# A change to a kernel

A Trainium2 kernel in raw Bass. Each change is traced through the code before it is run; then its result is given, and at the end why.

## The inputs

From the reference program:

~~~python
kernel_name = 'mk_xattn_ffn_d1_seqx_r4_a5bc08'
~~~

The reference program's inputs, by name, type and shape:

~~~text
x: float32 [8, 256, 256]
ctx_1024: float32 [8, 77, 256]
mask_Bx1xSxS2_ik1: int32 [8, 1, 256, 77]
L0_xattn_Wq: float32 [256, 256]
L0_xattn_bq: float32 [256]
L0_xattn_Wk: float32 [256, 256]
L0_xattn_bk: float32 [256]
L0_xattn_Wv: float32 [256, 256]
L0_xattn_bv: float32 [256]
L0_xattn_Wo: float32 [256, 256]
L0_xattn_bo: float32 [256]
L0_ffn_w_router: float32 [16, 256]
L0_ffn_gate_up_proj: float32 [16, 256, 1024]
L0_ffn_down_proj: float32 [16, 512, 256]
L0_ffn_w_gate: float32 [512, 256]
L0_ffn_w_up: float32 [512, 256]
L0_ffn_w_down: float32 [256, 512]
~~~

## The kernel

This version passes the check below. Parts that the changes do not touch are left out, as marked.

~~~python
from contextlib import ExitStack
import concourse.bass as bass
from concourse import mybir
F32 = mybir.dt.float32
F16 = mybir.dt.float16
BF16 = mybir.dt.bfloat16
I32 = mybir.dt.int32
ALU = mybir.AluOpType
ACT = mybir.ActivationFunctionType
AX_X = mybir.AxisListType.X
P = 128
# ... lines 12 to 19 stand in the diff
    B, S, D = x.shape
    K = ctxT.shape[3]
    DC = D // P
    QT = S // P
    T = B * S
    NTT = T // P
    H = 16
    HD = D // H
# ... lines 28 to 35 stand in the diff
    FC = FF // P
    NT = NTT + E - 1
    UB = QT * H // HU
    UT = UB // QT
    NE = B - EARLY
    R = B - NE
    assert UB == 8 and DC == 2 and QT == 2 and E == 16 and NTT == 16 and FC == 4 and B == 8
    ctx = ExitStack()
    with ctx:
        def sb(name, shape, dt=F32):
            return ctx.enter_context(nc.sbuf_tensor(name, shape, dt))
        def sem(name):
            return ctx.enter_context(nc.semaphore(name))
        slots_in = nc.dram_tensor("slots_in", [NT * P, D + 1], F32, kind="Internal").ap()
        base = nc.dram_tensor("base", [T, D], F32, kind="Internal").ap()
        ps = ctx.enter_context(nc.psum_tensor("ps", [P, 8, 512], F32))
        bank_s, bank_pt, bank_o, bank_f, bank_m = (0, 1), (2, 3), 4, 5, (6, 7)
        bank_g, bank_u, bank_d, bank_x = (0, 1), (2, 3), (4, 5), (6, 7)
        bank_x2 = (bank_m[0], *bank_pt)
        bank_cnt, bank_l = 4, 5
        ident = sb("ident", [P, P])
        ones = sb("ones", [P, P])
        before = sb("before", [P, P])
# ... lines 59 to 65 stand in the diff
        rank_rev = sb("rank_rev", [P, E])
        tile_lo = sb("tile_lo", [P, NTT])
        tile_no = sb("tile_no", [1, NT])
        w_qkvo = sb("w_qkvo", [P, 4, DC, D])
        b_qk = sb("b_qk", [P, 2, DC])
        bq_scaled = sb("bq_scaled", [P, DC])
        b_vo = sb("b_vo", [P, 2, D])
        w_r = sb("w_r", [P, DC, E])
        w_gu = sb("w_gu", [P, DC, 2 * FF])
        w_d = sb("w_d", [P, FC, D])
        x_in = [sb(f"x_in{s}", [P, QT, D]) for s in range(2)]
        ctx_in = [sb(f"ctx_in{s}", [P, DC, K]) for s in range(2)]
        mask_in = [sb(f"mask_in{s}", [P, QT, K], I32) for s in range(2)]
        cap = [sb(f"cap{s}", [P, QT, K]) for s in range(2)]
        seen = sb("seen", [P, QT, K])
# ... lines 81 to 83 left out
        rstd = sb("rstd", [P, QT])
        xn = sb("xn", [P, QT, D])
        xnT = sb("xnT", [P, DC, S])
        qT = [sb(f"qT{s}", [P, DC, S]) for s in range(2)]
# ... lines 88 to 103 stand in the diff
        mvb = sb("mvb", [P, QT, 2])
        var_eps2 = sb("var_eps2", [P, QT])
        rstd2 = sb("rstd2", [P, QT])
        xn2_now = [sb(f"xn2_now{s}", [P, QT, D]) for s in range(2)]
        xn2 = sb("xn2", [P, NTT, D + 1])
# ... lines 109 to 132 left out
        gated = [sb(f"gated{s}", [P, S]) for s in range(2)]
        act_g = [sb(f"act_g{s}", [P, 512]) for s in range(2)]
        hT = [sb(f"hT{s}", [P, FC, S]) for s in range(2)]
        w_e = [sb(f"w_e{s}", [P, DC * 2 * FF + FC * D]) for s in range(NBUF)]
        xs = [sb(f"xs{s}", [P, D + 1]) for s in range(NBUF)]
        token = [sb(f"token{s}", [P, 1], I32) for s in range(NBUF)]
        xsT = [qT[s][:, 0, :].rearrange("p (c n) -> p c n", c=DC) for s in range(2)]
        ys = [qT[s][:, 1, :] for s in range(2)]
        xb = [attT[:, s, :] for s in range(2)]
        w_attn_in, w_attn_rest_in, w_ffn_in = sem("w_attn_in"), sem("w_attn_rest_in"), sem("w_ffn_in")
        in_ready = [sem(f"in_ready{s}") for s in range(2)]
# ... lines 144 to 157 stand in the diff
        xs_ready, cnt_psum, slot_ready, tile_e_ready = sem("xs_ready"), sem("cnt_psum"), sem("slot_ready"), sem("tile_e_ready")
        zero_ready, slots_zeroed, scattered = sem("zero_ready"), sem("slots_zeroed"), sem("scattered")
        gu_psum, silu_done, h_ready, d_psum, shared_added = sem("gu_psum"), sem("silu_done"), sem("h_ready"), sem("d_psum"), sem("shared_added")
        early_psum, early_tanh, early_gated, early_h, early_down, early_added = (sem(n) for n in (
            "early_psum", "early_tanh", "early_gated", "early_h", "early_down", "early_added"))
        xn2_kept, score_ready = sem("xn2_kept"), sem("score_ready")
        we_in = [sem(f"we_in{s}") for s in range(NBUF)]
        xs_in = [sem(f"xs_in{s}") for s in range(NBUF)]
        xsT_psum, xsT_out, egu_psum, esilu_done = sem("xsT_psum"), sem("xsT_out"), sem("egu_psum"), sem("esilu_done")
        eh_ready, ed_psum, ys_ready = sem("eh_ready"), sem("ed_psum"), sem("ys_ready")
        ys_out = [sem(f"ys_out{s}") for s in range(2)]
        xb_in = [sem(f"xb_in{s}") for s in range(2)]
        token_ready, base_stored, xb_init = sem("token_ready"), sem("base_stored"), sem("xb_init")
        parted = [sem(f"parted{i}") for i in range(2)]
        block = ctx.enter_context(nc.Block())
        def batches(eng, body):
            for n in range(EARLY):
                body(n // 2, n % 2, n)
            with eng.Fori(1, B // 2 - 1) as i:
# ... lines 177 to 179 left out
        def unit_at(q, s, k):
            if k >= 0:
                return q, s, k
            return (q, 0, k + UB) if s else (q - 1, 1, k + UB)
# ... lines 184 to 192 left out
        def _(sp):
# ... lines 194 to 201 left out
            sp.dma_start(b_vo[:, :, :], vobias.rearrange("(o a) d -> o a d", o=1).to_broadcast([P, 2, D])).then_inc(w_attn_in, 16)
# ... lines 203 to 208 left out
            sp.dma_start(slots_in.rearrange("(j p) d -> p j d", p=P),
                         no_token[:, :].rearrange("p (o d) -> p o d", o=1).to_broadcast([P, NT, D + 1])).then_inc(slots_zeroed, 16)
# ... lines 211 to 230 left out
            def store_base(g):
                if g < NE:
                    sp.wait_ge(early_added, g + 1)
                else:
                    sp.wait_ge(shared_added, g + 1 - NE)
# ... lines 236 to 253 left out
        def _(pool):
            pool.memset(no_token[:, 0:D], 0.0).then_inc(zero_ready, 1)
            pool.iota(no_token[:, D:D + 1], pattern=[[0, 1]], base=T, channel_multiplier=1,
                      allow_small_or_imprecise_dtypes=True).then_inc(zero_ready, 1)
            pool.iota(xn2[:, :, D], pattern=[[P, NTT]], base=0, channel_multiplier=1,
                      allow_small_or_imprecise_dtypes=True).then_inc(zero_ready, 1)
            pool.memset(ident[:, :], 0.0).then_inc(const_base, 1)
            pool.memset(ones[:, :], 1.0).then_inc(const_base, 1)
            pool.memset(neghalf[:, :], -0.5).then_inc(const_ready, 1)
            pool.wait_ge(const_base, 2)
            pool.affine_select(out=ident[:, :], in_=ident[:, :], compare_op=ALU.not_equal, fill=1.0,
                               base=0, pattern=[[-1, P]], channel_multiplier=1).then_inc(const_ready, 1)
            pool.affine_select(out=before[:, :], in_=ones[:, :], compare_op=ALU.is_gt, fill=0.0,
                               base=0, pattern=[[1, P]], channel_multiplier=-1).then_inc(const_ready, 1)
            pool.affine_select(out=headblk[:, :], in_=ones[:, 0:HC], compare_op=ALU.is_ge, fill=0.0,
                               base=0, pattern=[[-HD, HC]], channel_multiplier=1).then_inc(const_base, 1)
            pool.wait_ge(const_base, 3)
            pool.affine_select(out=headblk[:, :], in_=headblk[:, :], compare_op=ALU.is_gt, fill=0.0,
                               base=HD, pattern=[[HD, HC]], channel_multiplier=-1).then_inc(const_ready, 1)
            pool.iota(rank_rev[:, :], pattern=[[-1, E]], base=E, channel_multiplier=0,
                      allow_small_or_imprecise_dtypes=True).then_inc(const_ready, 1)
            pool.iota(tile_lo[:, :], pattern=[[P, NTT]], base=0, channel_multiplier=0,
                      allow_small_or_imprecise_dtypes=True).then_inc(const_ready, 1)
# ... lines 277 to 290 stand in the diff
                pool.tensor_tensor(rstd[:, :], var_eps[:, :], neghalf[:, 0:QT], ALU.pow).then_inc(rstd_ready, 1)
            def rstd_second(q, s):
                pool.wait_ge(ve2_ready, 2 * q + (s + 1))
                pool.tensor_tensor(rstd2[:, :], var_eps2[:, :], neghalf[:, 0:QT], ALU.pow).then_inc(rstd2_ready, 1)
            def keep_residual(q, s):
                b = 2 * q + s
                pool.tensor_tensor(x1[:, bass.ds(QT * b, QT), :], x_in[s][:, :, :],
                                   b_vo[:, 1:2, :].to_broadcast([P, QT, D]), ALU.add).then_inc(xres_ready, 1)
            def spread_keys(q, s, c):
                b = 2 * q + s
                if c == 0:
                    pool.wait_ge(kv_out, DC * (b + 1))
# ... lines 303 to 334 stand in the diff
                    if k == 0 and n != B - 1:
# ... lines 336 to 360 stand in the diff
            pool.wait_ge(slots_zeroed, 16)
            pool.wait_ge(xs_ready, NTT)
            for t in range(NTT):
                pool.indirect_dma_start(slots_in, bass.IndirectOffsetOnAxis(ap=slot[:, t:t + 1], axis=0),
                                        xn2[:, t, :], None).then_inc(scattered, 16)
            tokens = out.rearrange("b s d -> (b s) d")
            def apart(i, j):
                if not isinstance(j, int) or j > 0:
                    pool.wait_ge(parted[i], j)
                pool.tensor_tensor(pool_carrier[:, i:i + 1], neghalf[0:1, 0:1], neghalf[0:1, 0:1], ALU.add).then_inc(parted[i], 1)
            def gather_base(j, s):
                pool.wait_ge(token_ready, j + 1)
                apart(0, j)
                pool.wait_ge(base_stored, 16 * B)
                pool.indirect_dma_start(xb[s % 2][:, :], None, base, bass.IndirectOffsetOnAxis(ap=token[s][:, 0:1], axis=0),
                                        bounds_check=T - 1, oob_is_err=False).then_inc(xb_in[s % 2], 16)
            def combine(q, s, j):
                if j is None or j < NT - 1:
# ... lines 379 to 391 left out
        def _(pe):
            def project_kv(q, s):
# ... lines 394 to 397 left out
                for k in range(DC):
                    mm = pe.matmul(ps[0:K, bank_m[0], 2 * K:2 * K + D], ctx_in[s][:, k, :], w_qkvo[:, 2, k, :],
                                   start=(k == 0), stop=(k == DC - 1))
                mm.then_inc(kv_psum, 1)
            def transpose_xn(q, s):
                b = 2 * q + s
                pe.wait_ge(xn_ready, 2 * (b + 1))
                for c in range(DC):
                    for t in range(QT):
                        mm = pe.transpose(ps[:, bank_m[1], c * S + t * P:c * S + (t + 1) * P],
                                          xn[:, t, c * P:(c + 1) * P], ident[:, :])
                mm.then_inc(xnT_psum, 1)
            def project_q(q, s):
                b = 2 * q + s
                pe.wait_ge(val_ready, b + 1)
                pe.wait_ge(xnT_out, b + 1)
                for c in range(DC):
                    for k in range(DC):
                        mm = pe.matmul(ps[:, bank_m[0], c * S:(c + 1) * S], w_qkvo[:, 0, k, c * P:(c + 1) * P],
                                       xnT[:, k, :], start=(k == 0), stop=(k == DC - 1))
                mm.then_inc(q_psum, 1)
            def score_pair(q, s, k, started):
                b = 2 * q + s
                t, c = k // UT, (k // 2) % DC
# ... lines 422 to 424 left out
                if started:
                    pe.wait_ge(s_masked, UB * b + k)
                for g in range(2):
                    half = slice(g * HALF, (g + 1) * HALF)
                    pe.matmul(ps[:, bank_s[g], 0:HU * K], qT[s][half, c, t * P:(t + 1) * P],
                              kblk[s][half, c, :, :].rearrange("p h k -> p (h k)"),
# ... lines 431 to 470 stand in the diff
                                       start=(k == 0), stop=(k == DC - 1))
                mm.then_inc(y_psum, 1)
            def early_transpose(g, ns):
                pe.wait_ge(xn2_ready, QT * (g + 1))
                for c in range(DC):
                    for t in range(QT):
                        mm = pe.transpose(ps[:, bank_f, c * S + t * P:c * S + (t + 1) * P],
                                          xn2_now[ns][:, t, c * P:(c + 1) * P], ident[:, :])
                mm.then_inc(xn2T_psum, 1)
            def early_gate_up(g, m, bank):
                for part in range(2):
                    col = part * FF + m * P
                    for k in range(DC):
                        mm = pe.matmul(ps[:, bank, part * S:(part + 1) * S], w_gu[:, k, col:col + P],
                                       xn2T[:, k, bass.ds(g * S, S)], start=(k == 0), stop=(k == DC - 1))
                mm.then_inc(early_psum, 1)
            def early_down_tile(hs, t):
                for k in range(FC):
                    mm = pe.matmul(ps[:, bank_f, t * D:(t + 1) * D], hT[hs][:, k, t * P:(t + 1) * P], w_d[:, k, :],
                                   start=(k == 0), stop=(k == FC - 1))
                mm.then_inc(early_down, 1)
            def early(q, s, k, last):
# ... lines 493 to 500 left out
                if k == 4:
                    if not last:
                        pe.wait_ge(q_out, DC * (b + 2))
                    early_gate_up(g, 2, bank_m[0])
# ... lines 505 to 510 left out
            def batch(q, s, n):
                b = 2 * q + s
                nq, ns = (q + 1, 0) if s else (q, 1)
                pq, pp = (q, 0) if s else (q - 1, 1)
# ... lines 515 to 522 stand in the diff
                        early_down_tile(1 - s, 1)
                    if k >= T_LAG or n != 0:
                        transpose_prob(*unit_at(q, s, k - T_LAG), n != 0 or k >= T_LAG + 2)
                    if k % 2 == 1 and k < UB - 1:
                        score_pair(q, s, k + 1, True)
                    elif k == UB - 1 and not last:
                        score_pair(nq, ns, 0, True)
                    if k == 3 and shared:
                        early(q, s, 3, last)
                    if k == 0 and not last:
                        pe.wait_ge(in_ready[ns], 48 * (nq + 1))
                        pe.wait_ge(q_out, DC * (b + 1))
                        project_kv(nq, ns)
                    if k == 2 and not last:
                        if n not in (0, 1):
                            pe.wait_ge(x1_added, b - 1)
# ... lines 539 to 552 stand in the diff
                        pe.wait_ge(w_ffn_in, 48)
# ... lines 554 to 560 stand in the diff
            pe.wait_ge(w_attn_rest_in, 16)
            batches(pe, batch)
            q7 = B // 2 - 1
            def router(g):
                pe.wait_ge(xn2T_out, g + 1)
                for t in range(QT * g, QT * (g + 1)):
                    for k in range(DC):
                        mm = pe.matmul(ps[:, bank_l, t * E:(t + 1) * E], xn2T[:, k, t * P:(t + 1) * P], w_r[:, k, :],
                                       start=(k == 0), stop=(k == DC - 1))
                return mm
            def transpose_xn2(g):
                rows = xn2_now[g % 2] if g >= B - 2 else xn2[:, QT * g:QT * (g + 1), :]
                if g >= B - 2:
# ... lines 574 to 576 left out
                for c in range(DC):
                    for t in range(QT):
                        mm = pe.transpose(ps[:, bank_x2[g - NE], c * S + t * P:c * S + (t + 1) * P],
                                          rows[:, t, c * P:(c + 1) * P], ident[:, :])
                mm.then_inc(xn2T_psum, 1)
            def gate_up(g, n, first):
                if not first:
                    pe.wait_ge(h_ready, 2 * g - 1 + n)
                for part, bank in ((0, bank_g[n]), (1, bank_u[n])):
                    for m in range(2):
                        col = part * FF + (2 * n + m) * P
                        for k in range(DC):
                            mm = pe.matmul(ps[:, bank, m * S:(m + 1) * S], w_gu[:, k, col:col + P],
                                           xn2T[:, k, bass.ds((g + NE) * S, S)], start=(k == 0), stop=(k == DC - 1))
                    mm.then_inc(gu_psum, 1)
            def down(g, s, first):
                pe.wait_ge(h_ready, 2 * (g + 1))
                if not first:
                    pe.wait_ge(shared_added, g - 1)
                for t in range(QT):
                    for k in range(FC):
                        mm = pe.matmul(ps[:, bank_d[s], t * D:(t + 1) * D], hT[s][:, k, t * P:(t + 1) * P], w_d[:, k, :],
# ... lines 599 to 616 stand in the diff
            router(B - 1).then_inc(l_psum, 1)
            pe.wait_ge(onehot_ready, 1)
            oh = onehot[:, :, :].rearrange("p t e -> p (t e)")
            pe.matmul(ps[:, bank_cnt, 0:NTT * E], before[:, :], oh, start=True, stop=True)
# ... lines 621 to 629 left out
            def transpose_rows(j, s, xq, first2):
# ... lines 631 to 633 left out
                for c in range(DC):
                    mm = pe.transpose(ps[:, bank_x[s % 2], c * P:(c + 1) * P], xs[s][:, c * P:(c + 1) * P], ident[:, :])
                mm.then_inc(xsT_psum, 1)
            def expert_gate_up(j, s, q, first2):
# ... lines 638 to 641 left out
                for part, bank in ((0, bank_g[s % 2]), (1, bank_u[s % 2])):
                    for m in range(FC):
                        for k in range(DC):
                            col = k * 2 * FF + part * FF + m * P
                            mm = pe.matmul(ps[:, bank, m * P:(m + 1) * P], w_e[s][:, col:col + P], xsT[s % 2][:, k, :],
                                           start=(k == 0), stop=(k == DC - 1))
                    mm.then_inc(egu_psum, 1)
            def expert_down(j, s, first2):
# ... lines 650 to 652 left out
                for k in range(FC):
                    col = DC * 2 * FF + k * D
                    mm = pe.matmul(ps[:, bank_d[s % 2], 0:D], hT[s % 2][:, k, 0:P], w_e[s][:, col:col + D],
                                   start=(k == 0), stop=(k == FC - 1))
                mm.then_inc(ed_psum, 1)
# ... lines 658 to 680 left out
        def _(act):
            def read_xnT(q, s):
                act.wait_ge(xnT_psum, 2 * q + (s + 1))
                act.activation(xnT[:, :, :].rearrange("p c n -> p (c n)"), ps[:, bank_m[1], :], ACT.Copy).then_inc(xnT_out, 1)
            def read_q(q, s):
                act.wait_ge(q_psum, 2 * q + (s + 1))
                for c in range(DC):
# ... lines 688 to 705 stand in the diff
                               ACT.Copy).then_inc(xn2T_out, 1)
            def keep_xn2(q, s):
                act.wait_ge(xn2_ready, 2 * QT * q + QT * (s + 1))
                act.activation(xn2[:, bass.ds(2 * QT * q + QT * s, QT), 0:D], xn2_now[s][:, :, :], ACT.Copy).then_inc(xn2_kept, 1)
            def gate_tanh(g, m, bank):
                act.wait_ge(early_psum, FC * g + (m + 1))
                act.activation(act_g[m % 2][:, 0:S], ps[:, bank, 0:S], ACT.Tanh, scale=0.5).then_inc(early_tanh, 1)
            def batch(q, s, n):
                nq, ns = (q + 1, 0) if s else (q, 1)
                pq, pp = (q, 0) if s else (q - 1, 1)
                g = 2 * q + (s - EARLY)
                shared = n is None or n >= EARLY
                for k in range(UB):
                    if shared:
                        if k == 2:
                            gate_tanh(g, 0, bank_f)
                        if k == 5:
                            gate_tanh(g, 2, bank_m[0])
                        if k == 6:
                            gate_tanh(g, 3, bank_f)
                    exponential(q, s, k)
# ... lines 727 to 733 stand in the diff
                        gate_tanh(g, 1, bank_f)
                    if k == 3 and n != B - 1:
                        read_q(nq, ns)
                    if k == 4 and n != 0:
                        read_attT(pq, pp)
# ... lines 739 to 744 left out
            for k in range(UB, UB + T_LAG):
                read_probT(B // 2 - 1, 1, k - T_LAG, True)
            for g in range(NE, B - 1):
                read_xn2T(g, bank_x2[g - NE])
            read_attT(B // 2 - 1, 1)
            keep_xn2(B // 2 - 1, 0)
            read_xn2T(B - 1, bank_x2[B - 1 - NE])
            keep_xn2(B // 2 - 1, 1)
            act.wait_ge(top_ready, 1)
            act.activation(eneg[:, :], top_l[:, :], ACT.Exp, scale=-1.0).then_inc(eneg_ready, 1)
# ... lines 755 to 761 left out
            act.wait_ge(xn2_kept, B)
            for t in range(NTT):
                act.activation(xn2[:, t, 0:D], xn2[:, t, 0:D], ACT.Identity, scale=score[:, t:t + 1]).then_inc(xs_ready, 1)
# ... lines 765 to 768 left out
            def tile(q, s, known):
# ... lines 770 to 773 left out
                act.activation(token[s][:, :], xs[s][:, D:D + 1], ACT.Copy).then_inc(token_ready, 1)
                act.activation(xsT[s % 2][:, :, :].rearrange("p c n -> p (c n)"), ps[:, bank_x[s % 2], 0:DC * P],
                               ACT.Copy).then_inc(xsT_out, 1)
# ... lines 777 to 785 left out
        def _(dve):
            def apart():
                dve.memset(carrier[:, :], 0.0)
            def ln1_stats(q, s):
# ... lines 790 to 798 left out
                dve.tensor_scalar(var_eps[:, :], mv[:, :, 1], EPS, None, ALU.add).then_inc(ve_ready, 1)
            def ln1_apply(q, s, started):
# ... lines 801 to 804 left out
                for t in range(QT):
                    dve.tensor_scalar(xn[:, t, :], x_in[s][:, t, :], mv[:, t, 0:1], rstd[:, t:t + 1],
                                      ALU.subtract, ALU.mult).then_inc(xn_ready, 1)
            def read_mask(q, s):
                b = 2 * q + s
                dve.tensor_scalar(seen[:, :, :], mask_in[s][:, :, :], 0.0, VISIBLE, ALU.not_equal, ALU.mult).then_inc(seen_ready, 1)
                dve.wait_ge(seen_ready, b + 1)
                dve.tensor_scalar(cap[s][:, :, :], seen[:, :, :], MASKED, None, ALU.add).then_inc(cap_ready, 1)
            def read_kv(q, s, started):
                b = 2 * q + s
                dve.wait_ge(kv_psum, b + 1)
                if started:
                    dve.wait_ge(kblk_ready, DC * b)
                    dve.wait_ge(vals_ready, b)
                for c in range(DC):
                    dve.tensor_scalar(kT[:, c, :], ps[:, bank_m[0], c * K:(c + 1) * K], b_qk[:, 1, c:c + 1], None,
                                      ALU.add).then_inc(kv_out, 1)
                dve.tensor_tensor(val[:, :], ps[0:K, bank_m[0], 2 * K:2 * K + D], b_vo[0:K, 0, :], ALU.add).then_inc(val_ready, 1)
            def mask_scores(q, s, k, started):
                b = 2 * q + s
                u = UB * b + k
                t = k // UT
                if k == 0:
# ... lines 828 to 862 stand in the diff
                dve.wait_ge(xres_ready, b + 1)
                here = x1[:, bass.ds(QT * b, QT), :]
                dve.tensor_tensor(here, ps[:, bank_m[1], :].rearrange("p (t d) -> p t d", t=QT), here, ALU.add).then_inc(x1_added, 1)
                dve.wait_ge(x1_added, b + 1)
# ... lines 867 to 874 left out
                dve.tensor_scalar(var_eps2[:, :], mvb[:, :, 1], EPS, None, ALU.add).then_inc(ve2_ready, 1)
            def ln2_apply(q, s):
                b = 2 * q + s
                dve.wait_ge(rstd2_ready, b + 1)
                for t in range(QT):
                    dve.tensor_scalar(xn2_now[s][:, t, :], x1[:, bass.ds(QT * b + t, 1), :].rearrange("p o d -> p (o d)"), mvb[:, t, 0:1],
                                      rstd2[:, t:t + 1], ALU.subtract, ALU.mult).then_inc(xn2_ready, 1)
            def early_hidden(q, s, m, bank):
# ... lines 883 to 885 left out
                dve.scalar_tensor_tensor(gated[m % 2][:, :], act_g[m % 2][:, 0:S], 1.0, ps[:, bank, 0:S],
                                         ALU.add, ALU.mult).then_inc(early_gated, 1)
                dve.wait_ge(early_gated, done)
                dve.tensor_tensor(hT[1 - s][:, m, :], ps[:, bank, S:2 * S], gated[m % 2][:, :], ALU.mult).then_inc(early_h, 1)
            def add_early(q, s):
# ... lines 891 to 893 left out
                dve.scalar_tensor_tensor(here, ps[:, bank_f, :].rearrange("p (t d) -> p t d", t=QT), 0.5, here,
                                         ALU.mult, ALU.add).then_inc(early_added, 1)
            def batch(q, s, n):
                nq, ns = (q + 1, 0) if s else (q, 1)
                pq, pp = (q, 0) if s else (q - 1, 1)
                last = n == B - 1
                shared = n is None or n >= EARLY
# ... lines 901 to 914 stand in the diff
                        add_attention(q - 1, s)
                    if k == 2 and not last:
# ... lines 917 to 951 stand in the diff
            def step(ins):
                ins.then_inc(route_step, 1)
                steps[0] += 1
                dve.wait_ge(route_step, steps[0])
            def over_e(ap):
                return ap.rearrange("p (t o) -> p t o", o=1).to_broadcast([P, NTT, E])
            def over_t(ap):
                return ap.rearrange("p (o e) -> p o e", o=1).to_broadcast([P, NTT, E])
            dve.wait_ge(l_psum, 1)
            lp = ps[:, bank_l, 0:NTT * E].rearrange("p (t e) -> p t e", t=NTT)
            dve.tensor_reduce(top_l[:, :], lp, AX_X, ALU.max).then_inc(top_ready, 1)
            dve.wait_ge(top_ready, 1)
            step(dve.tensor_tensor(pick[:, :, :], lp, over_e(top_l[:, :]), ALU.is_equal))
            step(dve.tensor_tensor(logits[:, :, :], pick[:, :, :], over_t(rank_rev[:, :]), ALU.mult))
            step(dve.tensor_reduce(top_w[:, :], logits[:, :, :], AX_X, ALU.max))
            dve.tensor_tensor(onehot[:, :, :], over_t(rank_rev[:, :]), over_e(top_w[:, :]), ALU.is_equal).then_inc(onehot_ready, 1)
            dve.wait_ge(eneg_ready, 1)
            step(dve.tensor_scalar(eneg1[:, :], eneg[:, :], 1.0, None, ALU.add))
            dve.reciprocal(score[:, :], eneg1[:, :]).then_inc(score_ready, 1)
            def hidden_out(g, n, s):
                dve.wait_ge(silu_done, 2 * g + n + 1)
                dve.wait_ge(gu_psum, 4 * g + 2 * n + 2)
                dve.tensor_tensor(hT[s][:, 2 * n:2 * n + 2, :].rearrange("p m n -> p (m n)"), act_g[n][:, :],
                                  ps[:, bank_u[n], :], ALU.mult).then_inc(h_ready, 1)
            def add_shared(g, s):
                dve.wait_ge(d_psum, g + 1)
                here = x1[:, bass.ds(QT * (g + NE), QT), :]
                dve.tensor_tensor(here, ps[:, bank_d[s], :].rearrange("p (t d) -> p t d", t=QT), here, ALU.add).then_inc(shared_added, 1)
# ... lines 980 to 995 left out
            dve.tensor_scalar(tile_w[:, :], tile_e_f[:, :], float(E - 1), float(P * wexp.shape[2]), ALU.min, ALU.mult).then_inc(tile_e_ready, 1)
# ... lines 997 to 1012 left out
            def expert_hidden(j, s, first2):
                dve.wait_ge(esilu_done, j + 1)
                dve.wait_ge(egu_psum, 2 * (j + 1))
                dve.tensor_tensor(hT[s % 2][:, :, 0:P], act_g[s % 2][:, :].rearrange("p (m n) -> p m n", m=FC),
                                  ps[:, bank_u[s % 2], :].rearrange("p (m n) -> p m n", m=FC), ALU.mult).then_inc(eh_ready, 1)
            def expert_rows(j, s, stored):
# ... lines 1019 to 1024 left out
                dve.tensor_tensor(ys[s % 2][:, :], ps[:, bank_d[s % 2], 0:D], xb[s % 2][:, :], ALU.add).then_inc(ys_ready, 1)
# ... lines 1026 to 1073 left out
~~~

## The check

Each version is built for the chip and then run in the instruction-level simulator with its race detector on. The run must end, and the outputs must be finite and agree with the reference within bounds. A version can fail by a data race, a semaphore race, a deadlock, NaN or inf, wrong values, a read of memory that it has not written, or a refusal by the build. The simulator fills memory that was never written with NaN and refuses most reads of bytes that still belong to an earlier tile.

## Change 1, to the kernel above

~~~diff
--- before.py
+++ after.py
@@ -12,8 +12,9 @@
 EPS = 1e-5
 MASKED = -1000000000.0
 VISIBLE = 3e38
-T_LAG = 3
-V_LAG = 4
+S_LAG = 2
+T_LAG = 4
+V_LAG = 6
 NBUF = 4
 EARLY = 3
 def xattn_moe(nc, x, ctxT, mask, wqkvoT, qkbias, vobias, wrT, wguT, wdT, wexp, out):
@@ -28,8 +29,7 @@
     HC = H // DC
     HU = HC // 2
     HALF = P // 2
-    VP = 3
-    VW = VP * HD + 1
+    HG = 2 * HD
     SCALE = HD ** -0.5
     E = wrT.shape[2]
     FF = wdT.shape[1] * P
@@ -59,7 +59,6 @@
         headblk = sb("headblk", [P, HC])
         halfblk = sb("halfblk", [P, HU])
         neghalf = sb("neghalf", [P, QT])
-        ident16 = sb("ident16", [P, P], F16)
         carrier = sb("carrier", [1, 1])
         pool_carrier = sb("pool_carrier", [1, 2])
         no_token = sb("no_token", [P, D + 1])
@@ -88,16 +87,12 @@
         kT = sb("kT", [P, DC, K])
         kblk = [sb(f"kblk{s}", [P, DC, HU, K]) for s in range(2)]
         val = sb("val", [K, D])
-        val_left = [sb(f"val_left{i}", [K, D]) for i in range(VP - 2)]
-        vals = [sb(f"vals{s}", [K, H, VW], BF16) for s in range(2)]
-        prob = [sb(f"prob{s}", [P, HU, K]) for s in range(4)]
-        prob_hi = [sb(f"prob_hi{s}", [P, HU, K], F16) for s in range(4)]
-        prob_lo = [sb(f"prob_lo{s}", [P, HU, K], F16) for s in range(4)]
-        top = [sb(f"top{s}", [P, HU]) for s in range(4)]
-        probT = [sb(f"probT{s}", [K, 2, HU, P], F16) for s in range(2)]
-        rden = [sb(f"rden{s}", [P, HC]) for s in range(2)]
-        att_sum = [sb(f"att_sum{s}", [P, HC, HD]) for s in range(2)]
-        att = sb("att", [P, QT, D])
+        vz = [sb(f"vz{s}", [K, H, HG]) for s in range(2)]
+        prob = [sb(f"prob{s}", [P, HU, K]) for s in range(UB)]
+        negtop = [sb(f"negtop{s}", [P, HU]) for s in range(UB)]
+        den = [sb(f"den{s}", [P, HU]) for s in range(UB)]
+        rden = [sb(f"rden{s}", [P, HU]) for s in range(UB)]
+        probT = [sb(f"probT{s}", [K, HU, P]) for s in range(4)]
         attT = sb("attT", [P, DC, S])
         x1 = sb("x1", [P, NTT, D])
         bn6b = sb("bn6b", [P, QT, 6])
@@ -144,14 +139,13 @@
         const_base, const_ready, bq_ready, const_dve = sem("const_base"), sem("const_ready"), sem("bq_ready"), sem("const_dve")
         ln_step, ve_ready, rstd_ready, xn_ready = sem("ln_step"), sem("ve_ready"), sem("rstd_ready"), sem("xn_ready")
         xres_ready, seen_ready, cap_ready = sem("xres_ready"), sem("seen_ready"), sem("cap_ready")
-        hi_ready, lo_ready, val_ready, val_step, vals_ready, att_summed = (sem(n) for n in (
-            "hi_ready", "lo_ready", "val_ready", "val_step", "vals_ready", "att_summed"))
+        vz_zero, val_ready, vals_ready = sem("vz_zero"), sem("val_ready"), sem("vals_ready")
         kv_psum, kv_out, kblk_ready = sem("kv_psum"), sem("kv_out"), sem("kblk_ready")
         xnT_psum, xnT_out, q_psum, q_out = sem("xnT_psum"), sem("xnT_out"), sem("q_psum"), sem("q_out")
-        s_psum, s_masked, s_top, s_shifted = sem("s_psum"), sem("s_masked"), sem("s_top"), sem("s_shifted")
+        s_psum, s_masked, s_top = sem("s_psum"), sem("s_masked"), sem("s_top")
         exp_done, pt_psum, pt_out, pv_done = sem("exp_done"), sem("pt_psum"), sem("pt_out"), sem("pv_done")
-        rden_ready, att_ready = sem("rden_ready"), sem("att_ready")
-        attT_psum, attT_out, y_psum, x1_added = sem("attT_psum"), sem("attT_out"), sem("y_psum"), sem("x1_added")
+        rden_ready, normalised = sem("rden_ready"), sem("normalised")
+        attT_out, y_psum, x1_added = sem("attT_out"), sem("y_psum"), sem("x1_added")
         ln2_step, ve2_ready, rstd2_ready, xn2_ready = sem("ln2_step"), sem("ve2_ready"), sem("rstd2_ready"), sem("xn2_ready")
         xn2T_psum, xn2T_out, l_psum = sem("xn2T_psum"), sem("xn2T_out"), sem("l_psum")
         route_step, top_ready, eneg_ready, onehot_ready = sem("route_step"), sem("top_ready"), sem("eneg_ready"), sem("onehot_ready")
@@ -277,14 +271,13 @@
             pool.iota(tile_no[:, :], pattern=[[1, NT]], base=0, channel_multiplier=0,
                       allow_small_or_imprecise_dtypes=True).then_inc(const_ready, 1)
             for s in range(2):
-                pool.memset(vals[s][:, :, VP * HD:VW], 1.0).then_inc(const_ready, 1)
+                pool.memset(vz[s][:, :, :], 0.0).then_inc(vz_zero, 1)
             pool.wait_ge(zero_ready, 3)
-            pool.wait_ge(const_ready, 9)
+            pool.wait_ge(const_ready, 7)
             pool.tensor_tensor(halfblk[:, :], headblk[:, 0:HU], headblk[:, HU:HC], ALU.add).then_inc(const_base, 1)
-            pool.tensor_copy(ident16[:, :], ident[:, :]).then_inc(const_ready, 1)
             pool.wait_ge(w_attn_in, 48)
             pool.wait_ge(const_base, 4)
-            pool.wait_ge(const_ready, 10)
+            pool.wait_ge(const_ready, 7)
             pool.tensor_scalar(bq_scaled[:, :], b_qk[:, 0, :], SCALE, None, ALU.mult).then_inc(bq_ready, 1)
             def rstd_first(q, s):
                 pool.wait_ge(ve_ready, 2 * q + (s + 1))
@@ -303,32 +296,21 @@
                 pool.tensor_tensor(kblk[s][:, c], kT[:, c:c + 1, :].to_broadcast([P, HU, K]),
                                    halfblk[:, :].rearrange("p (h o) -> p h o", o=1).to_broadcast([P, HU, K]),
                                    ALU.mult).then_inc(kblk_ready, 1)
-            def split_values(q, s, n, step):
-                b = 2 * q + s
-                part = lambda i: vals[s][:, :, i * HD:(i + 1) * HD]
-                left = [val, *val_left]
-                heads = lambda a: a[:, :].rearrange("k (h d) -> k h d", h=H)
-                if step == 0:
-                    pool.wait_ge(val_ready, b + 1)
-                    if n not in (0, 1):
-                        pool.wait_ge(pv_done, UB * (b - 1))
-                    pool.tensor_tensor(part(0), heads(left[0]), heads(no_token[0:K, 0:D]), ALU.add).then_inc(val_step, 1)
-                    pool.wait_ge(val_step, 3 * b + 1)
-                    pool.tensor_tensor(heads(left[1]), heads(left[0]), part(0), ALU.subtract).then_inc(val_step, 1)
+            def place_values(q, s, n):
+                b = 2 * q + s
+                pool.wait_ge(val_ready, b + 1)
+                if n in (0, 1):
+                    pool.wait_ge(vz_zero, 2)
                 else:
-                    pool.wait_ge(val_step, 3 * b + 2)
-                    pool.tensor_tensor(part(1), heads(left[1]), heads(no_token[0:K, 0:D]), ALU.add).then_inc(val_step, 1)
-                    pool.wait_ge(val_step, 3 * b + 3)
-                    pool.tensor_tensor(part(2), heads(left[1]), part(1), ALU.subtract).then_inc(vals_ready, 1)
-            def shift(q, s, k):
-                pool.wait_ge(s_top, UB * (2 * q + s) + (k + 1))
-                pool.tensor_tensor(prob[k % 4][:, :, :], prob[k % 4][:, :, :],
-                                   top[k % 4][:, :].rearrange("p (h o) -> p h o", o=1).to_broadcast([P, HU, K]),
-                                   ALU.subtract).then_inc(s_shifted, 1)
-            def low_part(q, s, k):
-                pool.wait_ge(hi_ready, UB * (2 * q + s) + (k + 1))
-                pool.tensor_tensor(prob_lo[k % 4][:, :, :], prob[k % 4][:, :, :], prob_hi[k % 4][:, :, :],
-                                   ALU.subtract).then_inc(lo_ready, 1)
+                    pool.wait_ge(pv_done, UB // 2 * (b - 1))
+                pairs = lambda a: a.rearrange("k (p a d) -> k p a d", a=2, d=HD)
+                pool.tensor_tensor(vz[s][:, :, :].rearrange("k (p a) (b d) -> k p (a b) d", a=2, b=2)[:, :, 0:4:3, :],
+                                   pairs(val[:, :]), pairs(no_token[0:K, 0:D]), ALU.add).then_inc(vals_ready, 1)
+            def normalise(q, s, k):
+                pool.wait_ge(rden_ready, UB * (2 * q + s) + (k + 1))
+                pool.tensor_tensor(prob[k][:, :, :], prob[k][:, :, :],
+                                   rden[k][:, :].rearrange("p (h o) -> p h o", o=1).to_broadcast([P, HU, K]),
+                                   ALU.mult).then_inc(normalised, 1)
             def batch(q, s, n):
                 nq, ns = (q + 1, 0) if s else (q, 1)
                 for k in range(UB):
@@ -336,25 +318,24 @@
                         rstd_first(nq, ns)
                     if k == 2 and n not in (0, 1):
                         rstd_second(q - 1, s)
-                    shift(q, s, k)
-                    if k >= 1 or n != 0:
-                        low_part(*unit_at(q, s, k - 1))
+                    if k >= S_LAG or n != 0:
+                        normalise(*unit_at(q, s, k - S_LAG))
                     if n == B - 1:
                         continue
                     if k == 2:
                         keep_residual(nq, ns)
                     if k in (3, 4):
                         spread_keys(nq, ns, k - 3)
-                    if k in (5, 6):
-                        split_values(nq, ns, None if n is None else n + 1, k - 5)
+                    if k == 5:
+                        place_values(nq, ns, None if n is None else n + 1)
             rstd_first(0, 0)
             for c in range(DC):
                 spread_keys(0, 0, c)
             keep_residual(0, 0)
-            split_values(0, 0, 0, 0)
-            split_values(0, 0, 0, 1)
+            place_values(0, 0, 0)
             batches(pool, batch)
-            low_part(B // 2 - 1, 1, UB - 1)
+            for k in range(UB - S_LAG, UB):
+                normalise(B // 2 - 1, 1, k)
             rstd_second(B // 2 - 1, 0)
             rstd_second(B // 2 - 1, 1)
             pool.wait_ge(slot_ready, 1)
@@ -431,40 +412,34 @@
                               start=True, stop=True).then_inc(s_psum, 1)
             def transpose_prob(q, s, k, started):
                 u = UB * (2 * q + s) + k
-                pe.wait_ge(lo_ready, u + 1)
+                pe.wait_ge(normalised, u + 1)
                 if started:
                     pe.wait_ge(pt_out, u - 1)
-                bank = ps[0:K, bank_pt[k % 2], :].bitcast(F16)
-                for i, part in enumerate((prob_hi, prob_lo)):
-                    for h in range(HU):
-                        mm = pe.transpose(bank[:, (i * HU + h) * P:(i * HU + h + 1) * P], part[k % 4][:, h, :], ident16[:, :])
+                for h in range(HU):
+                    mm = pe.transpose(ps[0:K, bank_pt[k % 2], h * P:(h + 1) * P], prob[k][:, h, :], ident[:, :])
                 mm.then_inc(pt_psum, 1)
-            def attend(q, s, k, started):
-                b = 2 * q + s
-                u = UB * b + k
-                c, g = (k // 2) % DC, k % 2
-                pe.wait_ge(pt_out, u + 1)
+            def attend_pair(q, s, k, started):
+                b = 2 * q + s
+                t, c = k // UT, (k // 2) % DC
+                pe.wait_ge(pt_out, UB * b + (k + 2))
                 if k == 0:
                     pe.wait_ge(vals_ready, b + 1)
-                if g == 0 and started:
-                    pe.wait_ge(att_ready, UB // 2 * b + k // 2)
-                for h in range(HU):
-                    o = ps[:, bank_o, (g * HU + h) * VW:(g * HU + h + 1) * VW]
-                    v = vals[s][:, c * HC + g * HU + h, :]
-                    pe.matmul(o, probT[k % 2][:, 0, h, :], v, start=True, stop=False)
-                    mm = pe.matmul(o, probT[k % 2][:, 1, h, :], v, start=False, stop=True)
+                    if started:
+                        pe.wait_ge(attT_out, b)
+                for a in range(2):
+                    for j in range(HC // 2):
+                        h = 2 * j + a
+                        mm = pe.matmul(ps[HG * j:HG * (j + 1), bank_o, c * S + t * P:c * S + (t + 1) * P],
+                                       vz[s][:, c * HC + h, :], probT[(k + h // HU) % 4][:, h % HU, :],
+                                       start=(a == 0), stop=(a == 1))
                 mm.then_inc(pv_done, 1)
-            def transpose_att(q, s):
-                b = 2 * q + s
-                pe.wait_ge(att_ready, UB // 2 * (b + 1))
-                for c in range(DC):
-                    for t in range(QT):
-                        mm = pe.transpose(ps[:, bank_m[1], c * S + t * P:c * S + (t + 1) * P],
-                                          att[:, t, c * P:(c + 1) * P], ident[:, :])
-                mm.then_inc(attT_psum, 1)
-            def project_out(q, s):
+            def project_out(q, s, last):
                 b = 2 * q + s
                 pe.wait_ge(attT_out, b + 1)
+                if last:
+                    pe.wait_ge(x1_added, b)
+                else:
+                    pe.wait_ge(xnT_out, b + 3)
                 for t in range(QT):
                     for k in range(DC):
                         mm = pe.matmul(ps[:, bank_m[1], t * D:(t + 1) * D], attT[:, k, t * P:(t + 1) * P], w_qkvo[:, 3, k, :],
@@ -515,8 +490,8 @@
                 last = n == B - 1
                 shared = n is None or n >= EARLY
                 for k in range(UB):
-                    if k >= V_LAG or n != 0:
-                        attend(*unit_at(q, s, k - V_LAG), n != 0 or k >= V_LAG + 2)
+                    if k % 2 == 0 and (k >= V_LAG or n != 0):
+                        attend_pair(*unit_at(q, s, k - V_LAG), n != 0)
                     if k == 1 and shared:
                         early_transpose(2 * q + (s - EARLY), 1 - s)
                     if k == 7 and shared:
@@ -539,14 +514,8 @@
                         transpose_xn(nq, ns)
                     if k == 3 and not last:
                         project_q(nq, ns)
-                    if k == 4 and n != 0:
-                        if last:
-                            pe.wait_ge(x1_added, b - 1)
-                        else:
-                            pe.wait_ge(xnT_out, b + 2)
-                        transpose_att(pq, pp)
                     if k == 6 and n != 0:
-                        project_out(pq, pp)
+                        project_out(pq, pp, last)
                     if k not in (3, 7) and shared:
                         early(q, s, k, last)
                     if k == 0 and n == EARLY - 1:
@@ -554,7 +523,7 @@
             pe.wait_ge(w_attn_in, 48)
             pe.wait_ge(in_ready[0], 48)
             project_kv(0, 0)
-            pe.wait_ge(const_ready, 10)
+            pe.wait_ge(const_ready, 7)
             transpose_xn(0, 0)
             project_q(0, 0)
             score_pair(0, 0, 0, False)
@@ -599,18 +568,16 @@
                                        start=(k == 0), stop=(k == FC - 1))
                 mm.then_inc(d_psum, 1)
             pe.wait_ge(early_added, NE)
-            for k in range(UB, UB + V_LAG):
+            for k in range(UB, UB + NE):
+                if k % 2 == 0:
+                    attend_pair(q7, 1, k - V_LAG, True)
                 if k - T_LAG < UB:
                     transpose_prob(q7, 1, k - T_LAG, True)
-                attend(q7, 1, k - V_LAG, True)
                 router(k - UB)
-            router(V_LAG)
             for g in range(NE, B - 1):
                 transpose_xn2(g)
-            pe.wait_ge(x1_added, B - 1)
-            transpose_att(q7, 1)
             router(NE)
-            project_out(q7, 1)
+            project_out(q7, 1, True)
             router(NE + 1)
             gate_up(0, 0, True)
             transpose_xn2(B - 1)
@@ -688,18 +655,24 @@
                     act.activation(qT[s][:, c, :], ps[:, bank_m[0], c * S:(c + 1) * S], ACT.Identity,
                                    bias=bq_scaled[:, c:c + 1], scale=SCALE).then_inc(q_out, 1)
             def read_attT(q, s):
-                act.wait_ge(attT_psum, 2 * q + (s + 1))
-                act.activation(attT[:, :, :].rearrange("p c n -> p (c n)"), ps[:, bank_m[1], :], ACT.Copy).then_inc(attT_out, 1)
+                b = 2 * q + s
+                act.wait_ge(pv_done, UB // 2 * (b + 1))
+                if not isinstance(b, int) or b > 0:
+                    act.wait_ge(y_psum, b)
+                act.activation(attT[:, :, :].rearrange("p c n -> p (c n)"), ps[:, bank_o, :], ACT.Copy).then_inc(attT_out, 1)
             def exponential(q, s, k):
-                act.wait_ge(s_shifted, UB * (2 * q + s) + (k + 1))
-                act.activation(prob[k % 4][:, :, :], prob[k % 4][:, :, :], ACT.Exp).then_inc(exp_done, 1)
+                act.wait_ge(s_top, UB * (2 * q + s) + (k + 1))
+                for h in range(HU):
+                    ins = act.activation(prob[k][:, h, :], prob[k][:, h, :], ACT.Exp, bias=negtop[k][:, h:h + 1],
+                                         accum_out=den[k][:, h:h + 1])
+                ins.then_inc(exp_done, 1)
             def read_probT(q, s, k, started):
-                u = UB * (2 * q + s) + k
-                act.wait_ge(pt_psum, u + 1)
+                b = 2 * q + s
+                act.wait_ge(pt_psum, UB * b + (k + 1))
                 if started:
-                    act.wait_ge(pv_done, u - 1)
-                act.activation(probT[k % 2][:, :, :, :].rearrange("p i h n -> p (i h n)"),
-                               ps[0:K, bank_pt[k % 2], :].bitcast(F16), ACT.Copy).then_inc(pt_out, 1)
+                    act.wait_ge(pv_done, UB // 2 * b + (k // 2 - 1))
+                act.activation(probT[k % 4][:, :, :].rearrange("p h n -> p (h n)"), ps[0:K, bank_pt[k % 2], :],
+                               ACT.Copy).then_inc(pt_out, 1)
             def read_xn2T(g, bank):
                 act.wait_ge(xn2T_psum, g + 1)
                 act.activation(xn2T[:, :, bass.ds(g * S, S)], ps[:, bank, :].rearrange("p (c n) -> p c n", c=DC),
@@ -727,7 +700,7 @@
                     if k == 1 and shared:
                         read_xn2T(g, bank_f)
                     if k >= T_LAG or n != 0:
-                        read_probT(*unit_at(q, s, k - T_LAG), n != 0 or k >= T_LAG + 2)
+                        read_probT(*unit_at(q, s, k - T_LAG), n != 0 or k >= T_LAG + 4)
                     if k == 2 and n != B - 1:
                         read_xnT(nq, ns)
                     if k == 3 and shared:
@@ -828,35 +801,15 @@
                     dve.wait_ge(cap_ready, b + 1)
                 dve.wait_ge(s_psum, u + 1)
                 if started:
-                    dve.wait_ge(lo_ready, u - 3)
-                dve.tensor_tensor(prob[k % 4][:, :, :], ps[:, bank_s[k % 2], 0:HU * K].rearrange("p (h k) -> p h k", h=HU),
+                    dve.wait_ge(pt_psum, u - 7)
+                dve.tensor_tensor(prob[k][:, :, :], ps[:, bank_s[k % 2], 0:HU * K].rearrange("p (h k) -> p h k", h=HU),
                                   cap[s][:, t:t + 1, :].to_broadcast([P, HU, K]), ALU.min).then_inc(s_masked, 1)
             def find_top(q, s, k):
                 dve.wait_ge(s_masked, UB * (2 * q + s) + (k + 1))
-                dve.tensor_reduce(top[k % 4][:, :], prob[k % 4][:, :, :], AX_X, ALU.max).then_inc(s_top, 1)
-            def high_part(q, s, k, started):
-                u = UB * (2 * q + s) + k
-                dve.wait_ge(exp_done, u + 1)
-                if started:
-                    dve.wait_ge(pt_psum, u - 3)
-                dve.tensor_copy(prob_hi[k % 4][:, :, :], prob[k % 4][:, :, :]).then_inc(hi_ready, 1)
-            def normalise(q, s, m, started=True):
-                t, c = m // DC, m % DC
-                n = QT * DC * (2 * q + s) + m
-                o = ps[:, bank_o, 0:HC * VW].rearrange("p (h v) -> p h v", h=HC)
-                dve.wait_ge(pv_done, 2 * n + 2)
-                if m > 1 or started:
-                    dve.wait_ge(att_ready, n - 1)
-                dve.reciprocal(rden[m % 2][:, :], o[:, :, VP * HD]).then_inc(rden_ready, 1)
-                dve.tensor_reduce(att_sum[m % 2][:, :, :], o[:, :, 0:VP * HD].rearrange("p h (i d) -> p h d i", i=VP),
-                                  AX_X, ALU.add).then_inc(att_summed, 1)
-                dve.wait_ge(rden_ready, n + 1)
-                dve.wait_ge(att_summed, n + 1)
-                if m == 0 and started:
-                    dve.wait_ge(attT_psum, 2 * q + s)
-                dve.tensor_tensor(att[:, t, c * P:(c + 1) * P].rearrange("p (h d) -> p h d", h=HC), att_sum[m % 2][:, :, :],
-                                  rden[m % 2][:, :].rearrange("p (h o) -> p h o", o=1).to_broadcast([P, HC, HD]),
-                                  ALU.mult).then_inc(att_ready, 1)
+                dve.tensor_reduce(negtop[k][:, :], prob[k][:, :, :], AX_X, ALU.max, negate=True).then_inc(s_top, 1)
+            def invert(q, s, k):
+                dve.wait_ge(exp_done, UB * (2 * q + s) + (k + 1))
+                dve.reciprocal(rden[k][:, :], den[k][:, :]).then_inc(rden_ready, 1)
             def add_attention(q, s):
                 b = 2 * q + s
                 dve.wait_ge(y_psum, b + 1)
@@ -901,14 +854,12 @@
                 for k in range(UB):
                     if k == 0 and not last:
                         ln1_stats(nq, ns)
-                    mask_scores(q, s, k, n != 0 or k >= 4)
-                    if k >= 1 or n != 0:
-                        high_part(*unit_at(q, s, k - 1), n != 0 or k >= 5)
+                    mask_scores(q, s, k, n != 0)
                     find_top(q, s, k)
+                    if k >= S_LAG or n != 0:
+                        invert(*unit_at(q, s, k - S_LAG))
                     if k == 0 and not last:
                         read_mask(nq, ns)
-                    if k == 1 and n != 0:
-                        normalise(pq, pp, 2)
                     if k == 1 and not last:
                         ln1_apply(nq, ns, True)
                     if k == 1 and n not in (0, 1):
@@ -917,35 +868,28 @@
                         read_kv(nq, ns, True)
                     if k == 2 and shared:
                         early_hidden(q, s, 0, bank_f)
-                    if k == 3 and n != 0:
-                        normalise(pq, pp, 3)
                     if k == 3 and n not in (0, 1):
                         ln2_apply(q - 1, s)
                     if k == 4 and shared:
                         early_hidden(q, s, 1, bank_f)
-                    if k == 5:
-                        normalise(q, s, 0, n != 0)
                     if k == 5 and shared:
                         early_hidden(q, s, 2, bank_m[0])
                     if k == 6 and shared:
                         early_hidden(q, s, 3, bank_f)
-                    if k == 7:
-                        normalise(q, s, 1, n != 0)
                     if k == 7 and shared:
                         add_early(q, s)
             dve.wait_ge(w_attn_in, 48)
-            dve.wait_ge(const_ready, 10)
+            dve.wait_ge(const_ready, 7)
             ln1_stats(0, 0)
             read_mask(0, 0)
             read_kv(0, 0, False)
             ln1_apply(0, 0, False)
             batches(dve, batch)
             q7 = B // 2 - 1
-            high_part(q7, 1, UB - 1, True)
+            for k in range(UB - S_LAG, UB):
+                invert(q7, 1, k)
             add_attention(q7, 0)
-            normalise(q7, 1, 2)
             ln2_apply(q7, 0)
-            normalise(q7, 1, 3)
             add_attention(q7, 1)
             ln2_apply(q7, 1)
             steps = [0]
~~~

### Trace

1. Hunks in order.
- Constants: S_LAG=2, T_LAG 3→4, V_LAG 4→6, VP/VW removed, HG=32.
- Buffers: ident16, val_left, vals, prob_hi/lo, top, att_sum and att go. vz[2], prob[8], negtop/den/rden[8] and fp32 probT[4] come.
- Semaphores: hi/lo_ready, val_step, att_summed, s_shifted, att_ready and attT_psum go. vz_zero and normalised come.
- Pool: vz memsets, const_ready total 7, place_values, normalise.
- PE: fp32 transpose_prob, attend_pair straight into transposed layout in bank_o (4), no transpose_att, project_out waits, and a tail of NE trips.
- ACT: read_attT from bank_o, exp with bias and accum_out, probT mod 4.
- DVE: mask wait `pt_psum, u - 7`, negated max, invert; the high_part and normalise calls are gone.

2. Space. Taking K=77, removed bytes are 256+1024+3136+4928+4928+64+4096+64+1024+2048=21568. Added bytes are 4096+9856+384+8192=22528. Growth is 960 B, and the full total cannot be formed from the printed lines.

3. const_ready increments are neghalf, ident, before, headblk, rank_rev, tile_lo and tile_no: 7. Every printed wait asks for 7. halfblk raises const_base to 4.

4. Is vz placed correctly? `(a b)` has four 16-wide cells, and `0:4:3` picks cell 0 (even head, low half) and cell 3 (odd head, high half). The matmul output at 32j for h=2j+a gives feature 32j+16a+d, the right head order. The a=0 matmul starts quadrant j and a=1 adds to it. The Trainium skill's PSUM page makes groups in different quadrants of one bank independent, so the four open groups do no harm. Output starts 0/32/64/96 with M=32 are legal column tiles.

5. vz reuse: place_values for b waits `UB // 2 * (b - 1)`. For b=2 that is 4, all of batch 0, reached at PE batch 1, k=4. Pool asks at k=5, so no cycle forms.

6. prob[k], u=8b+k: `pt_psum >= u-7` means unit u-8 has been transposed. That implies normalised, rden_ready and exp_done for it, so negtop, den and rden are free too. At k=7, pt_psum 8b comes from PE k=3.

7. exp: four activations, the last one incrementing. ScalarE is a strict FIFO and the update fires on completion, so exp_done covers all four. bias and accum_out are [P,1] operands in SBUF. Masked rows give -1e9+1e9=0, which is finite.

8. probT[k%4]: for unit 4 of batch 0, pv_done≥1, pair 0, attended at PE batch 0 k=6. For unit 0 of batch b, pv_done≥4b-1, which frees units 4 and 5. For unit 2, 4b. All match.

9. bank_o: read_attT(b) waits pv_done 4(b+1), and pair 0 of b+1 waits attT_out b+1. attT reuse waits `y_psum, b`. Bank 7: project_out(b) waits xnT_out b+3 (n=1: 3, n=6: 8), or x1_added b at the end (6, then 7). Closed by these waits.

10. Tail: k=8..12 attends 2, 4, 6; transposes 4..7; router 0..4. Attending 6 waits pt_out 64 before transpose_xn2(6) writes bank 2. ACT reads xn2T(5) and (6), then attT(7), and PE reaches project_out after both transposes. No cycle.

11. Removed attends carried waits. Which accesses leaned on them? bank_f (5) is read by DVE add_early in batch b-1, k=7, its last act there. PE writes bank_f next in `early_transpose`, batch b, k=1, whose only wait is `xn2_ready, QT * (g + 1)`. With g=b-3 that mark is set by ln2_apply at DVE batch b-1, k=3, well before add_early.

12. What ordered it before? At k=1 PE first ran attend(unit 5 of b-1), waiting pt_out 8(b-1)+6. ACT gave that in batch b, k=0, after exponential(b,0), which waited s_shifted(b,0), hence s_top(b,0), a DVE instruction behind add_early(b-1). So the old odd-k attend closed the hazard.

13. Does anything close it now? Take b=4 with g=1, against add_early of g=0 in batch 3.
- PE batch 3 k=7: transpose_prob(3) waits normalised 28; score_pair(4,0) waits s_masked 32, from the head of DVE k=7, before add_early.
- PE batch 4 k=0: attend_pair(3, unit 2) waits pt_out 28, from ACT batch 3 k=7, behind s_top(unit 31), which is still before add_early.
- transpose_prob(3, unit 4) waits normalised 29, from invert at DVE batch 3 k=6, and pt_out 27.
- project_kv waits in_ready and q_out 10, the latter from ACT batch 3 k=3.
- PE batch 4 k=1: `k % 2 == 0` skips the attend, and early_transpose follows with xn2_ready 4 only.
None of these implies early_added 1.

14. Could unseen lines close it? The start of `early` (493–500), which runs at k=0, and three lines of score_pair are left out, as are the SP load waits. `early_transpose` is printed whole, and the printed waits alone were enough before. Nothing printed waits on early_added inside the batches.

15. Physically, DVE reads bank 5 after early_down, while PE goes on past its own last down tile into a few matmuls and then transposes into bank 5. The skill's PSUM page states that a TensorE write and a VectorE read on one bank × quadrant collide, with no arbitration. Even if DVE is usually quicker, no semaphore orders the pair.

16. Other transitive orders: kblk reuse is covered by normalise(1)←s_psum of batch b; act_g by s_top through exponential; xn2_now by y_psum (b-1) behind the earlier early_transpose. These stay closed.

17. Weighing: arithmetic, layout, new buffers and the tail hold up. The one open place is bank_f between add_early(b-1) and early_transpose(b), first met in batch 4, since the lengthened lag and paired attends remove the wait that reached past add_early. The forecast is a data race on PSUM bank 5, with some doubt left by the omitted lines of `early`.

Verdict before the run: it fails with a data race (chance of passing: 27 in 100).

### Result

The version failed with a data race.

~~~text
PsumBankConflict: PSUM bank conflict (core 0): PE WRITE(ps) and the earlier DVE READ(ps) both use PSUM bank 5, partitions 0-31, and nothing orders them: the earlier instruction is DVE instruction #188 and engine PE is only synchronized with DVE instructions through #186.
Prior Instruction I-3575 : DVE TensorScalarPtr out=[dt.float32@x1_set:R[DVE_tmp_3573][[4096, 128], [1, 512]]] in=[dt.float32@ps_set+2560:[[4096, 128], [1, 512]], 0.5, dt.float32@x1_set:R[DVE_tmp_3573][[4096, 128], [1, 512]]] op0=AluOpType.mult reverse0=False op1=AluOpType.add reverse1=False apply_transpose=False is_tensor_scalar_addr=False is_scalar_tensor_tensor=True is_tensor_tensor_scan=False negate_second_output=False  update:S[early_added]++1
Current Instruction I-1452 :  PE Matmult wait:S[xn2_ready]>=R[PE_tmp_1449] out=[dt.float32@ps_set+2560:[[4096, 128], [1, 128]]] in=[dt.float32@ident_set:[[128, 128], [1, 128]], dt.float32@xn2_now1_set:[[512, 128], [1, 128]]] start_tensor_calc=True stop_tensor_calc=True is_transpose=True tile_size=(128, 128) tile_position=(0, 0) 
~~~

## Trying a fix

Steps 11 to 13 found this: DVE #188 is the `early_added` read of `add_early`, PE's I-1452 the `early_transpose` write at `ps_set+2560`, bank 5. PE is synchronized only through DVE #186. The transpose must wait for the previous group's `early_added`.

~~~diff
--- before.py
+++ after.py
@@ -448,4 +448,5 @@
             def early_transpose(g, ns):
                 pe.wait_ge(xn2_ready, QT * (g + 1))
+                pe.wait_ge(early_added, g)
                 for c in range(DC):
                     for t in range(QT):
~~~

Count `g` covers `add_early` of groups 0 to g-1, so each reuse of bank 5 follows its last read; group 0 waits for zero. No cycle is likely: the previous group's last down tile is issued at k=7 of the batch before, ahead of this wait. The later increment follows this group's own matmuls, so the count is safe. Bank 6 stays closed through `s_masked`. A second fault behind left-out lines is the remaining risk. Chance of passing: 84 in 100.

The patched version passed the check.

The run shows that the single wait closes the race, and the check found no second fault, on the simulator alone; the patched version was not run on a chip. It cures the fault: the wait asks for the last read of the bank and no later event. It holds PE's queue ahead of the transposes until that read has completed, and keeps the longer lags and paired attends.

## Why change 1 failed

The deciding rule is from the Trainium skill's PSUM page: a TensorE write and a VectorE read of one bank and quadrant need ordering. Before the change, the odd-trip `attend` supplied it through `pt_out`, ACT's wait on `s_shifted` and Pool's wait on DVE's `s_top`. On a chip an overlap raises `PSUM_COLLISION` and can give wrong data, and an early transpose would overwrite unread down sums.

The trace in hindsight. The forecast was right. Steps 11 to 13 decided it: the pair, the lost wait and the reach of the waits that remained all recount correctly. The doubt in step 14, whether the left-out start of `early` or of `score_pair` closes the pair, is settled by the message: PE knew too little of DVE. Steps 13, 14 and 16 leaned in part on unprinted lines.

To carry over. When a change removes a wait, or moves it by a longer pipeline lag or by running its step on alternate trips, list for each PSUM bank reused after it which wait ordered the last access by another engine to the same quadrants, and follow the remaining waits to see how far they reach.
